# A change to a kernel

A Trainium2 kernel in raw Bass. Each change is traced through the code before it is run; then its result is given, and at the end why.

## The inputs

From the reference program:

~~~python
kernel_name = 'mk_lm_tower_d1_tok_ids1024_r4_fb086f'
~~~

The reference program's inputs, by name, type and shape:

~~~text
x: int32 [8, 1024]
L0_tok_token_table: float32 [12500, 128]
L0_tok_op_table: float32 [10, 128]
L0_tok_var_table: float32 [10, 128]
L0_tok_const_table: float32 [10, 128]
L0_tok_struct_table: float32 [10, 128]
L0_tok_special_table: float32 [12460, 128]
L0_attn_W_Q: float32 [8, 256, 32]
L0_attn_W_K: float32 [8, 256, 32]
L0_attn_W_V: float32 [8, 256, 32]
L0_attn_W_G: float32 [256, 256]
L0_attn_W_O: float32 [256, 256]
L0_attn_gn_weight: float32 [256]
L0_attn_gn_bias: float32 [256]
L0_ffn_rhs: float32 [256, 256]
~~~

## The kernel

This version passes the check below.

~~~python
from contextlib import ExitStack
import numpy as np
import concourse.bass as bass
from concourse import mybir
P = 128
BATCH, SEQ = 8, 1024
D = 256
HEADS, HD = 8, 32
PT = SEQ // P
TILES = BATCH * PT
KC = D // P
HG = 2
HPG = HEADS // HG
LAST = 4
LEAD = 2
HEAD = LAST + 2
EPS = 1e-5
ROUND = 1.5 * 2.0 ** 23
QMAX = 127.0
ALU = mybir.AluOpType
ACT = mybir.ActivationFunctionType
F32 = mybir.dt.float32
BF16 = mybir.dt.bfloat16
I32 = mybir.dt.int32
AX = mybir.AxisListType
def live(it, o):
    return not isinstance(it, int) or 0 <= 8 * it + o < TILES
def wait(eng, sem, count):
    if not isinstance(count, int) or count > 0:
        eng.wait_ge(sem, count)
def wait_apart(eng, past, *waits):
    counts = [(sem, n if isinstance(n, int) else eng.to_reg(n)) for sem, n in waits]
    eng.wait_ge(past, 1)
    for sem, n in counts:
        wait(eng, sem, n)
def slots(eng, slot):
    for o in range(HEAD):
        slot(0, o)
    with eng.Fori(0, BATCH - 1) as it:
        for o in range(HEAD, HEAD + PT):
            slot(it, o)
    for o in range(TILES - PT + HEAD, TILES + LAST):
        slot(0, o)
def build(nc, ids, table, cos_t, sin_t, w_qk, w_v, w_g, w_o, gn, rhs, ident_d, mean_d, out):
    with ExitStack() as ctx:
        def sb(name, shape, dt=F32):
            return ctx.enter_context(nc.sbuf_tensor(name, shape, dt))
        def psum(name, shape, dt=F32):
            return ctx.enter_context(nc.psum_tensor(name, shape, dt))
        def sem(name):
            return ctx.enter_context(nc.semaphore(name))
        bank_qk = psum("bank_qk", [P, 2 * D])
        bank_vg = psum("bank_vg", [P, 2, D])
        ps_s = [psum(f"bank_s{g}", [P, HPG, P]) for g in range(HG)]
        bank_kv = psum("bank_kv", [P, D])
        bank_y = psum("bank_y", [P, D])
        ps_qkt = psum("bank_qkt", [P, 4, P])
        bank_o = psum("bank_o", [P, 2, D])
        ps_qk, ps_var = bank_qk, bank_qk[:, 0:D]
        ps_v, ps_g = bank_vg[:, 0, :], bank_vg[:, 1, :]
        ps_xt = ps_s[0][:, 0:KC, :].rearrange("p c n -> p (c n)")
        ps_qt = ps_s[1][:, 0:KC, :].rearrange("p c n -> p (c n)")
        ps_kv, ps_yt = bank_kv[:, :], bank_y[:, :]
        ps_out, ps_acc = bank_o[:, 0, :], bank_o[:, 1, :]
        ids_sb = sb("ids_sb", [P, TILES], I32)
        cos_sb = sb("cos_sb", [P, PT, 2 * D])
        sin_sb = sb("sin_sb", [P, PT, 2 * D])
        wqk_sb = sb("wqk_sb", [P, KC, 2 * D])
        wv_sb = sb("wv_sb", [P, KC, D])
        wg_sb = sb("wg_sb", [P, KC, D])
        wo_sb = sb("wo_sb", [P, KC, D])
        gn_sb = sb("gn_sb", [P, 4])
        rhs_sb = sb("rhs_sb", [P, KC, D])
        ident = sb("ident", [P, P])
        head_mean = sb("head_mean", [P, P])
        ones = sb("ones", [P, P])
        eps_col = sb("eps_col", [P, 1])
        neg_half = sb("neg_half", [P, 1])
        pool_eps = sb("pool_eps", [P, 1])
        wv_mean = sb("wv_mean", [P, KC * HEADS])
        rq_amax = sb("rq_amax", [P, 2])
        rq_scale = sb("rq_scale", [P, 2])
        rq_inv = sb("rq_inv", [P, 2])
        rq_t = sb("rq_t", [P, 2, D])
        rq_row = sb("rq_row", [P, 2, P])
        rhs_q = sb("rhs_q", [P, KC, D], BF16)
        rhs_scale = sb("rhs_scale", [P, D])
        idx = sb("idx", [P, PT], I32)
        h0 = sb("h0", [P, PT, D])
        stats1 = sb("stats1", [P, 6])
        mv1 = sb("mv1", [P, 2])
        ve1 = sb("ve1", [P, 1])
        rstd1 = sb("rstd1", [P, 1])
        xhat = sb("xhat", [P, D])
        xT = sb("xT", [P, 2, KC, P])
        rot_a = sb("rot_a", [P, 2 * D])
        rot_b = sb("rot_b", [P, 2 * D])
        qk_rot = sb("qk_rot", [P, 2, 2 * D])
        v_sb = sb("v_sb", [P, 4, D])
        g_abs = sb("g_abs", [P, D])
        g_exp = sb("g_exp", [P, D])
        g_log = sb("g_log", [P, D])
        sig_log = sb("sig_log", [P, D])
        sig = sb("sig", [P, D])
        gate = sb("gate", [P, 4, HG, P])
        qbd = sb("qbd", [P, 4, HG, HPG, P])
        kT = sb("kT", [P, 2, HG, P])
        sT = sb("sT", [P, 2, HG, HPG, P])
        state = sb("state", [P, 2, HG, P])
        y2 = sb("y2", [P, D])
        ln_var = sb("ln_var", [P, D])
        y_rstd = sb("y_rstd", [P, HG, P])
        y_scaled = sb("y_scaled", [P, HG, P])
        zT = sb("zT", [P, 2, HG, P])
        h2 = sb("h2", [P, 2, D])
        stats2 = sb("stats2", [P, 6])
        mv2 = sb("mv2", [P, 2])
        ve2 = sb("ve2", [P, 1])
        rstd2 = sb("rstd2", [P, 1])
        x2 = sb("x2", [P, D])
        amax = sb("amax", [P, 1])
        x2_scale = sb("x2_scale", [P, 2])
        x2_inv = sb("x2_inv", [P, 1])
        q_cut = sb("q_cut", [P, D])
        q_big = sb("q_big", [P, D])
        qT = sb("qT", [P, KC, P], BF16)
        deq = sb("deq", [P, 2, D])
        res = sb("res", [P, PT, D])
        loaded_ids = sem("loaded_ids")
        loaded = sem("loaded")
        loaded_tab = [sem("loaded_tab0"), sem("loaded_tab1")]
        setup_dve = sem("setup_dve")
        setup_pe = sem("setup_pe")
        setup_pool = sem("setup_pool")
        idx_ready = sem("idx_ready")
        gathered = [sem(f"gathered{p}") for p in range(PT)]
        stored = [sem(f"stored{p}") for p in range(PT)]
        stats1_done = sem("stats1_done")
        mv1_done = sem("mv1_done")
        ve1_done = sem("ve1_done")
        rstd1_done = sem("rstd1_done")
        xhat_done = sem("xhat_done")
        xt_done = sem("xt_done")
        xt_copied = sem("xt_copied")
        qk_done = sem("qk_done")
        vg_done = sem("vg_done")
        rot_a_done = sem("rot_a_done")
        rot_b_done = sem("rot_b_done")
        rot_added = sem("rot_added")
        v_copied = sem("v_copied")
        g_abs_done = sem("g_abs_done")
        g_exp_done = sem("g_exp_done")
        g_log_done = sem("g_log_done")
        sig_log_done = sem("sig_log_done")
        sig_done = sem("sig_done")
        gate_done = sem("gate_done")
        qkt_done = sem("qkt_done")
        qkt_copied = sem("qkt_copied")
        s_done = [sem(f"s_done{g}") for g in range(HG)]
        s_copied = [sem(f"s_copied{g}") for g in range(HG)]
        s_masked = [sem(f"s_masked{g}") for g in range(HG)]
        kv_done = sem("kv_done")
        state_done = sem("state_done")
        y_done = sem("y_done")
        y2_done = sem("y2_done")
        var_done = sem("var_done")
        ln_done = sem("ln_done")
        y_rstd_done = sem("y_rstd_done")
        y_scaled_done = sem("y_scaled_done")
        z_done = sem("z_done")
        out_done = sem("out_done")
        h2_done = sem("h2_done")
        stats2_done = sem("stats2_done")
        mv2_done = sem("mv2_done")
        ve2_done = sem("ve2_done")
        rstd2_done = sem("rstd2_done")
        x2_done = sem("x2_done")
        amax_done = sem("amax_done")
        scale_done = sem("scale_done")
        inv_done = sem("inv_done")
        cut_done = sem("cut_done")
        q_done = sem("q_done")
        qt_done = sem("qt_done")
        qt_copied = sem("qt_copied")
        acc_done = sem("acc_done")
        deq_done = sem("deq_done")
        res_done = sem("res_done")
        N_LOADS = 8
        block = ctx.enter_context(nc.Block())
        @block.sync
        def _(sp):
            sp.dma_start(ids_sb[:, :], ids).then_inc(loaded_ids, 16)
            for dst, src in ((ident[:, :], ident_d), (rhs_sb[:, :, :], rhs), (wv_sb[:, :, :], w_v),
                             (wqk_sb[:, :, :], w_qk), (wg_sb[:, :, :], w_g), (gn_sb[:, :], gn),
                             (head_mean[:, :], mean_d), (wo_sb[:, :, :], w_o)):
                sp.dma_start(dst, src).then_inc(loaded, 16)
            for half in range(2):
                part = slice(half * PT // 2, (half + 1) * PT // 2)
                sp.dma_start(cos_sb[:, part, :], cos_t[:, part, :]).then_inc(loaded_tab[half], 16)
                sp.dma_start(sin_sb[:, part, :], sin_t[:, part, :]).then_inc(loaded_tab[half], 16)
            def slot(it, o):
                f = o - LAST
                if live(it, f):
                    wait(sp, res_done, 8 * it + f + 1)
                    sp.dma_start(out[bass.ds((8 * it + f) * P, P), :], res[:, f % PT, :])\
                      .then_inc(stored[f % PT], 16)
            slots(sp, slot)
            for p in range(PT):
                sp.wait_ge(stored[p], 16 * BATCH)
        @block.gpsimd
        def _(pool):
            nc.gpsimd.memset(neg_half[:, :], -0.5).then_inc(setup_pool, 1)
            nc.gpsimd.memset(pool_eps[:, :], EPS).then_inc(setup_pool, 1)
            pool.wait_ge(loaded_ids, 16)
            pool.wait_ge(setup_pool, 2)
            def gather(it, o):
                p = o % PT
                wait(pool, h2_done, 8 * it + o - PT + 1)
                nc.gpsimd.tensor_copy(idx[:, p:p + 1], ids_sb[:, bass.ds(8 * it + o, 1)])\
                  .then_inc(idx_ready, 1)
                wait_apart(pool, setup_pool, (idx_ready, 8 * it + o + 1))
                pool.indirect_dma_start(h0[:, p, :], None, table,
                                        bass.IndirectOffsetOnAxis(ap=idx[:, p:p + 1], axis=0))\
                    .then_inc(gathered[p], 16)
            def norm1(it, a):
                wait(pool, mv1_done, 8 * it + a + 1)
                wait(pool, rstd1_done, 8 * it + a)
                nc.gpsimd.tensor_tensor(ve1[:, :], mv1[:, 1:2], pool_eps[:, :], ALU.add)\
                  .then_inc(ve1_done, 1)
                wait(pool, ve1_done, 8 * it + a + 1)
                wait(pool, xhat_done, 8 * it + a)
                nc.gpsimd.tensor_tensor(rstd1[:, :], ve1[:, :], neg_half[:, :], ALU.pow)\
                  .then_inc(rstd1_done, 1)
            def slot(it, o):
                if live(it, o + LEAD):
                    gather(it, o + LEAD)
                if live(it, o + 1):
                    norm1(it, o + 1)
                b, c, e, f = o, o - 1, o - 3, o - LAST
                if live(it, b):
                    wait(pool, rot_b_done, 8 * it + b + 1)
                    wait(pool, y_done, 8 * it + b - 2)
                    nc.gpsimd.tensor_tensor(qk_rot[:, b % 2, :], rot_a[:, :], rot_b[:, :], ALU.add)\
                      .then_inc(rot_added, 1)
                if live(it, e):
                    wait(pool, mv2_done, 8 * it + e + 1)
                    wait(pool, rstd2_done, 8 * it + e)
                    nc.gpsimd.tensor_tensor(ve2[:, :], mv2[:, 1:2], pool_eps[:, :], ALU.add)\
                      .then_inc(ve2_done, 1)
                    wait(pool, ve2_done, 8 * it + e + 1)
                    wait(pool, x2_done, 8 * it + e)
                    nc.gpsimd.tensor_tensor(rstd2[:, :], ve2[:, :], neg_half[:, :], ALU.pow)\
                      .then_inc(rstd2_done, 1)
                if live(it, c):
                    for g in range(HG):
                        wait_apart(pool, setup_pool, (s_copied[g], 8 * it + c + 1))
                        sg = sT[:, c % 2, g, :, :]
                        nc.gpsimd.affine_select(out=sg, in_=sg, compare_op=ALU.is_ge, fill=0.0, base=0,
                                                pattern=[[0, HPG], [1, P]], channel_multiplier=-1)\
                          .then_inc(s_masked[g], 1)
                if live(it, f):
                    wait(pool, deq_done, 8 * it + f + 1)
                    if live(it, f - 2):
                        wait(pool, stored[(f - 2) % PT], 16 * (it + (f - 2) // PT + 1))
                    nc.gpsimd.tensor_tensor(res[:, f % PT, :], deq[:, f % 2, :], h2[:, f % 2, :],
                                            ALU.add).then_inc(res_done, 1)
            for o in range(LEAD):
                gather(0, o)
            norm1(0, 0)
            slots(pool, slot)
        @block.vector
        def _(dve):
            n = [0]
            def step(ins):
                n[0] += 1
                ins.then_inc(setup_dve, 1)
                dve.wait_ge(setup_dve, n[0])
            def layer_stats1(it, a):
                wait(dve, gathered[a % PT], 16 * (it + a // PT) + 16)
                wait(dve, mv1_done, 8 * it + a)
                nc.vector.bn_stats(stats1[:, :], h0[:, a % PT, :]).then_inc(stats1_done, 1)
            def layer_aggr1(it, a):
                wait_apart(dve, setup_dve, (stats1_done, 8 * it + a + 1), (ve1_done, 8 * it + a),
                           (xhat_done, 8 * it + a))
                nc.vector.bn_aggr(mv1[:, :], stats1[:, :]).then_inc(mv1_done, 1)
            def normalise1(it, a):
                wait(dve, rstd1_done, 8 * it + a + 1)
                wait(dve, xt_done, 8 * it + a)
                nc.vector.tensor_scalar(xhat[:, :], h0[:, a % PT, :], mv1[:, 0:1], rstd1[:, :],
                                        ALU.subtract, ALU.mult).then_inc(xhat_done, 1)
            step(nc.vector.memset(eps_col[:, :], EPS))
            step(nc.vector.memset(ones[:, :], 1.0))
            for r in range(4):
                step(nc.vector.memset(qbd[:, r, :, :, :], 0.0))
            dve.wait_ge(loaded, 16 * N_LOADS)
            wv = wv_sb[:, :, :].rearrange("p c (h d) -> p (c h) d", d=HD)
            step(nc.vector.tensor_reduce(wv_mean[:, :], wv, AX.X, ALU.add))
            step(nc.vector.tensor_scalar(wv_mean[:, :], wv_mean[:, :], 1.0 / HD, None, ALU.mult))
            step(nc.vector.tensor_tensor(wv, wv, wv_mean[:, :].unsqueeze(2).to_broadcast([P, KC * HEADS, HD]),
                                         ALU.subtract))
            dve.wait_ge(setup_pe, 1)
            for m in range(2):
                step(nc.vector.tensor_reduce(rq_amax[:, m:m + 1], ps_s[m][:, 0:2, :], AX.XY, ALU.max,
                                             apply_absolute_value=True))
            step(nc.vector.tensor_scalar(rq_scale[:, :], rq_amax[:, :], 1e-12, 1.0 / QMAX, ALU.max, ALU.mult))
            step(nc.vector.reciprocal(rq_inv[:, :], rq_scale[:, :]))
            for m in range(2):
                rt = rq_t[:, m, :]
                step(nc.vector.tensor_scalar(rt, ps_s[m][:, 0:2, :].rearrange("p a b -> p (a b)"),
                                             rq_inv[:, m:m + 1], QMAX, ALU.mult, ALU.min))
                step(nc.vector.tensor_scalar(rt, rt, -QMAX, ROUND, ALU.max, ALU.add))
                step(nc.vector.tensor_scalar(rt, rt, ROUND, None, ALU.subtract))
                step(nc.vector.tensor_scalar(rq_row[:, m, :], ones[:, :], rq_scale[:, m:m + 1], None, ALU.mult))
            setup_quant = n[0]
            dve.wait_ge(setup_pe, 2)
            for c in range(KC):
                step(nc.vector.tensor_copy(rhs_q[:, c, :], ps_s[c][:, 2:4, :].rearrange("p a b -> p (a b)")))
            step(nc.vector.tensor_copy(rhs_scale[:, :], ps_qkt[:, 0:2, :].rearrange("p a b -> p (a b)")))
            nc.setup_marks = (setup_quant, n[0])
            def slot(it, o):
                a, b, c, d, e, f = o + 1, o, o - 1, o - 2, o - 3, o - LAST
                t = 8 * it
                if live(it, f):
                    wait(dve, acc_done, t + f + 1)
                    wait(dve, res_done, t + f - 1)
                    nc.vector.scalar_tensor_tensor(deq[:, f % 2, :], ps_acc, x2_scale[:, f % 2:f % 2 + 1],
                                                   rhs_scale[:, :], ALU.mult, ALU.mult).then_inc(deq_done, 1)
                if live(it, a):
                    layer_stats1(it, a)
                if live(it, c):
                    wait(dve, g_log_done, t + c + 1)
                    wait(dve, sig_done, t + c)
                    nc.vector.scalar_tensor_tensor(sig_log[:, :], ps_g, 0.0, g_log[:, :],
                                                   ALU.min, ALU.subtract).then_inc(sig_log_done, 1)
                if live(it, b):
                    wait(dve, qk_done, t + b + 1)
                    wait(dve, rot_added, t + b)
                    nc.vector.tensor_tensor(rot_a[:, :], ps_qk[:, :], cos_sb[:, b % PT, :], ALU.mult)\
                      .then_inc(rot_a_done, 1)
                if live(it, a):
                    layer_aggr1(it, a)
                if live(it, b):
                    swapped = ps_qk[:, :].rearrange("p (h s e) -> p h s e", s=2, e=HD // 2)[:, :, ::-1, :]
                    nc.vector.tensor_tensor(
                        rot_b[:, :].rearrange("p (h s e) -> p h s e", s=2, e=HD // 2), swapped,
                        sin_sb[:, b % PT, :].rearrange("p (h s e) -> p h s e", s=2, e=HD // 2),
                        ALU.mult).then_inc(rot_b_done, 1)
                if live(it, e):
                    wait(dve, out_done, t + e + 1)
                    wait(dve, res_done, t + e - 1)
                    nc.vector.tensor_tensor(h2[:, e % 2, :], ps_out, h0[:, e % PT, :], ALU.add)\
                      .then_inc(h2_done, 1)
                    wait(dve, h2_done, t + e + 1)
                    wait(dve, mv2_done, t + e)
                    nc.vector.bn_stats(stats2[:, :], h2[:, e % 2, :]).then_inc(stats2_done, 1)
                if live(it, c):
                    wait(dve, sig_done, t + c + 1)
                    wait(dve, z_done, t + c - 3)
                    nc.vector.tensor_tensor(gate[:, c % 4, :, :].rearrange("p g n -> p (g n)"), ps_g,
                                            sig[:, :], ALU.mult).then_inc(gate_done, 1)
                if live(it, a):
                    normalise1(it, a)
                if live(it, e):
                    wait_apart(dve, setup_dve, (stats2_done, t + e + 1), (x2_done, t + e))
                    nc.vector.bn_aggr(mv2[:, :], stats2[:, :]).then_inc(mv2_done, 1)
                if live(it, e):
                    wait(dve, rstd2_done, t + e + 1)
                    wait(dve, cut_done, t + e)
                    nc.vector.tensor_scalar(x2[:, :], h2[:, e % 2, :], mv2[:, 0:1], rstd2[:, :],
                                            ALU.subtract, ALU.mult).then_inc(x2_done, 1)
                if live(it, e):
                    wait(dve, x2_done, t + e + 1)
                    wait(dve, scale_done, t + e)
                    nc.vector.tensor_reduce(amax[:, :], x2[:, :], AX.X, ALU.max,
                                            apply_absolute_value=True).then_inc(amax_done, 1)
                if live(it, e):
                    wait(dve, amax_done, t + e + 1)
                    wait(dve, deq_done, t + e - 1)
                    nc.vector.tensor_scalar(x2_scale[:, e % 2:e % 2 + 1], amax[:, :], 1e-12, 1.0 / QMAX,
                                            ALU.max, ALU.mult).then_inc(scale_done, 1)
                    wait(dve, scale_done, t + e + 1)
                    wait(dve, cut_done, t + e)
                    nc.vector.reciprocal(x2_inv[:, :], x2_scale[:, e % 2:e % 2 + 1]).then_inc(inv_done, 1)
                    wait(dve, inv_done, t + e + 1)
                    wait(dve, q_done, t + e)
                    nc.vector.tensor_scalar(q_cut[:, :], x2[:, :], x2_inv[:, :], QMAX, ALU.mult, ALU.min)\
                      .then_inc(cut_done, 1)
                    wait(dve, cut_done, t + e + 1)
                    wait(dve, qt_done, t + e)
                    nc.vector.tensor_scalar(q_big[:, :], q_cut[:, :], -QMAX, ROUND, ALU.max, ALU.add)\
                      .then_inc(q_done, 1)
                if live(it, d):
                    wait(dve, y_rstd_done, t + d + 1)
                    wait(dve, z_done, t + d)
                    for g in range(HG):
                        ins = nc.vector.scalar_tensor_tensor(y_scaled[:, g, :], ps_yt[:, g * P:g * P + P],
                                                             gn_sb[:, g:g + 1], y_rstd[:, g, :],
                                                             ALU.mult, ALU.mult)
                    ins.then_inc(y_scaled_done, 1)
                    wait(dve, y_scaled_done, t + d + 1)
                    wait(dve, out_done, t + d - 1)
                    for g in range(HG):
                        ins = nc.vector.scalar_tensor_tensor(zT[:, d % 2, g, :], y_scaled[:, g, :],
                                                             gn_sb[:, 2 + g:3 + g], gate[:, d % 4, g, :],
                                                             ALU.add, ALU.mult)
                    ins.then_inc(z_done, 1)
                if live(it, c) and c % PT < PT - 1:
                    u = 7 * (it + c // PT) + c % PT
                    wait(dve, kv_done, u + 1)
                    wait(dve, y_done, t + c)
                    new = state[:, (c + 1) % 2, :, :].rearrange("p g n -> p (g n)")
                    if c % PT == 0:
                        nc.vector.tensor_copy(new, ps_kv).then_inc(state_done, 1)
                    else:
                        wait(dve, state_done, u)
                        nc.vector.tensor_tensor(new, ps_kv, state[:, c % 2, :, :].rearrange("p g n -> p (g n)"),
                                                ALU.add).then_inc(state_done, 1)
            layer_stats1(0, 0)
            layer_aggr1(0, 0)
            normalise1(0, 0)
            dve.wait_ge(loaded_tab[0], 32)
            dve.wait_ge(loaded_tab[1], 32)
            slots(dve, slot)
        setup_quant, setup_all = nc.setup_marks
        @block.tensor
        def _(pe):
            pe.wait_ge(loaded, 16 * N_LOADS)
            for m in range(2):
                for c in range(KC):
                    ins = pe.transpose(ps_s[m][:, c, :], rhs_sb[:, c, m * P:m * P + P], ident[:, :])
            ins.then_inc(setup_pe, 1)
            pe.wait_ge(setup_dve, setup_quant)
            for c in range(KC):
                for m in range(2):
                    pe.transpose(ps_s[c][:, 2 + m, :], rq_t[:, m, c * P:c * P + P], ident[:, :])
            for m in range(2):
                ins = pe.transpose(ps_qkt[:, m, :], rq_row[:, m, :], ident[:, :])
            ins.then_inc(setup_pe, 1)
            pe.wait_ge(setup_dve, setup_all)
            def transpose_x(it, a):
                wait(pe, xhat_done, 8 * it + a + 1)
                wait(pe, s_copied[0], 8 * it + a - 1)
                for c in range(KC):
                    ins = pe.transpose(ps_xt[:, c * P:c * P + P], xhat[:, c * P:c * P + P], ident[:, :])
                ins.then_inc(xt_done, 1)
            def slot(it, o):
                a, b, c, d, e = o + 1, o, o - 1, o - 2, o - 3
                t = 8 * it
                if live(it, b):
                    wait(pe, xt_copied, t + b + 1)
                    wait(pe, ln_done, t + b - 2)
                    for k in range(KC):
                        ins = pe.matmul(ps_qk[:, :], xT[:, b % 2, k, :], wqk_sb[:, k, :],
                                        start=(k == 0), stop=(k == KC - 1))
                    ins.then_inc(qk_done, 1)
                if live(it, e):
                    wait(pe, z_done, t + e + 1)
                    wait(pe, deq_done, t + e)
                    for k in range(KC):
                        ins = pe.matmul(ps_out, zT[:, e % 2, k, :], wo_sb[:, k, :],
                                        start=(k == 0), stop=(k == KC - 1))
                    ins.then_inc(out_done, 1)
                if live(it, d):
                    wait(pe, y_scaled_done, t + d)
                    if d % PT:
                        wait(pe, state_done, 7 * (it + d // PT) + d % PT)
                    for g in range(HG):
                        wait(pe, s_masked[g], t + d + 1)
                        parts = [(v_sb[:, d % 4, g * P:g * P + P], sT)]
                        if d % PT:
                            parts.append((state[:, d % 2, g, :], qbd))
                        for n, (left, right) in enumerate(parts):
                            for h in range(HPG):
                                moving = right[:, d % 2, g, h, :] if right is sT else right[:, d % 4, g, h, :]
                                ins = pe.matmul(ps_yt[h * HD:h * HD + HD, g * P:g * P + P],
                                                left[:, h * HD:h * HD + HD], moving,
                                                start=(n == 0), stop=(n == len(parts) - 1))
                    ins.then_inc(y_done, 1)
                if live(it, b):
                    wait(pe, gate_done, t + b)
                    for k in range(KC):
                        ins = pe.matmul(ps_v, xT[:, b % 2, k, :], wv_sb[:, k, :],
                                        start=(k == 0), stop=(k == KC - 1))
                if live(it, d):
                    wait(pe, y2_done, t + d + 1)
                    if live(it, b):
                        wait(pe, rot_b_done, t + b + 1)
                    pe.matmul(ps_var, head_mean[:, :], y2[:, :], start=True, stop=True).then_inc(var_done, 1)
                if live(it, b):
                    for m in range(HG):
                        for k in range(KC):
                            ins = pe.matmul(ps_g[:, m * P:m * P + P], wg_sb[:, k, m * P:m * P + P],
                                            xT[:, b % 2, k, :], start=(k == 0), stop=(k == KC - 1))
                    ins.then_inc(vg_done, 1)
                if live(it, c):
                    wait(pe, qkt_copied, t + c + 1)
                    for g in range(HG):
                        if g == 0 and live(it, b):
                            wait(pe, xt_copied, t + b + 1)
                        if g == 1:
                            wait(pe, qt_copied, t + c - 2)
                        wait(pe, s_copied[g], t + c)
                        pe.matmul(ps_s[g][:, :, :].rearrange("p h n -> p (h n)"), kT[:, c % 2, g, :],
                                  qbd[:, c % 4, g, :, :].rearrange("p h n -> p (h n)"),
                                  start=True, stop=True).then_inc(s_done[g], 1)
                    if c % PT < PT - 1:
                        u = 7 * (it + c // PT) + c % PT
                        wait(pe, v_copied, t + c + 1)
                        wait(pe, state_done, u)
                        for g in range(HG):
                            ins = pe.matmul(ps_kv[:, g * P:g * P + P],
                                            qk_rot[:, c % 2, D + g * P:D + g * P + P],
                                            v_sb[:, c % 4, g * P:g * P + P], start=True, stop=True)
                        ins.then_inc(kv_done, 1)
                if live(it, a):
                    transpose_x(it, a)
                if live(it, e):
                    wait(pe, q_done, t + e + 1)
                    if live(it, c):
                        wait(pe, s_copied[1], t + c + 1)
                    for k in range(KC):
                        ins = pe.transpose(ps_qt[:, k * P:k * P + P], q_big[:, k * P:k * P + P], ident[:, :])
                    ins.then_inc(qt_done, 1)
                if live(it, e):
                    wait(pe, qt_copied, t + e + 1)
                    wait(pe, h2_done, t + e + 1)
                    for k in range(KC):
                        ins = pe.matmul(ps_acc, qT[:, k, :], rhs_q[:, k, :], start=(k == 0), stop=(k == KC - 1))
                    ins.then_inc(acc_done, 1)
                if live(it, b):
                    wait(pe, rot_added, t + b + 1)
                    wait(pe, qkt_copied, t + b)
                    for m in range(4):
                        ins = pe.transpose(ps_qkt[:, m, :], qk_rot[:, b % 2, m * P:m * P + P], ident[:, :])
                    ins.then_inc(qkt_done, 1)
            transpose_x(0, 0)
            slots(pe, slot)
        @block.scalar
        def _(act):
            nc.scalar.preload_act_table_set("natural_log_exp_and_others")
            act.wait_ge(setup_dve, setup_all)
            def copy_xt(it, a):
                wait(act, xt_done, 8 * it + a + 1)
                wait(act, vg_done, 8 * it + a - 1)
                nc.scalar.copy(xT[:, a % 2, :, :].rearrange("p c n -> p (c n)"), ps_xt)\
                  .then_inc(xt_copied, 1)
            def slot(it, o):
                a, b, c, d, e = o + 1, o, o - 1, o - 2, o - 3
                t = 8 * it
                if live(it, c):
                    wait(act, vg_done, t + c + 1)
                    wait(act, g_exp_done, t + c)
                    nc.scalar.activation(g_abs[:, :], ps_g, ACT.Abs).then_inc(g_abs_done, 1)
                    wait(act, g_abs_done, t + c + 1)
                    wait(act, g_log_done, t + c)
                    nc.scalar.activation(g_exp[:, :], g_abs[:, :], ACT.Exp, scale=-1.0).then_inc(g_exp_done, 1)
                    wait(act, g_exp_done, t + c + 1)
                    wait(act, sig_log_done, t + c)
                    nc.scalar.activation(g_log[:, :], g_exp[:, :], ACT.Ln, bias=1.0).then_inc(g_log_done, 1)
                    wait(act, sig_log_done, t + c + 1)
                    wait(act, gate_done, t + c)
                    nc.scalar.activation(sig[:, :], sig_log[:, :], ACT.Exp).then_inc(sig_done, 1)
                if live(it, d):
                    wait(act, y_done, t + d + 1)
                    wait(act, var_done, t + d)
                    nc.scalar.activation(y2[:, :], ps_yt, ACT.Square).then_inc(y2_done, 1)
                if live(it, d):
                    wait(act, var_done, t + d + 1)
                    wait(act, y_rstd_done, t + d)
                    nc.scalar.activation(ln_var[:, :], ps_var, ACT.Ln, bias=eps_col[:, :]).then_inc(ln_done, 1)
                    wait(act, ln_done, t + d + 1)
                    wait(act, y_scaled_done, t + d)
                    nc.scalar.activation(y_rstd[:, :, :].rearrange("p g n -> p (g n)"), ln_var[:, :], ACT.Exp,
                                         scale=-0.5).then_inc(y_rstd_done, 1)
                def copy_scores(g):
                    wait(act, s_done[g], t + c + 1)
                    wait(act, y_done, t + c - 1)
                    nc.scalar.copy(sT[:, c % 2, g, :, :], ps_s[g][:, :, :]).then_inc(s_copied[g], 1)
                if live(it, b):
                    wait(act, vg_done, t + b + 1)
                    wait(act, y_done, t + b - 3)
                    nc.scalar.copy(v_sb[:, b % 4, :], ps_v).then_inc(v_copied, 1)
                if live(it, c):
                    copy_scores(0)
                if live(it, c):
                    copy_scores(1)
                if live(it, a):
                    copy_xt(it, a)
                if live(it, e):
                    wait(act, qt_done, t + e + 1)
                    wait(act, acc_done, t + e)
                    nc.scalar.activation(qT[:, :, :].rearrange("p c n -> p (c n)"), ps_qt, ACT.Copy,
                                         bias=-ROUND).then_inc(qt_copied, 1)
                if live(it, b):
                    wait(act, qkt_done, t + b + 1)
                    wait(act, y_done, t + b - 3)
                    for h in range(HPG):
                        rows = slice(h * HD, h * HD + HD)
                        nc.scalar.copy(qbd[rows, b % 4, :, h, :], ps_qkt[rows, 0:2, :])
                    wait(act, s_done[1], t + b - 1)
                    nc.scalar.copy(kT[:, b % 2, :, :], ps_qkt[:, 2:4, :]).then_inc(qkt_copied, 1)
            copy_xt(0, 0)
            slots(act, slot)
def rotation_tables():
    f = np.float32
    half = HD // 2
    pos = np.arange(SEQ, dtype=f)
    scale_vec = (np.arange(0, HD, 2, dtype=f) + f(0.4 * HD)) / f(1.4 * HD)
    inv_freq = f(1.0) / f(10000.0) ** (np.arange(half, dtype=f) / f(half))
    ang = (pos[:, None] * inv_freq[None, :]).astype(np.float64)
    gamma = f(1.0) - np.exp(np.linspace(np.log(1.0 / 32), np.log(1.0 / 128), HEADS).astype(f))
    log_amp = (np.log(scale_vec.astype(np.float64))[None, None, :] / 128.0
               + np.log(gamma.astype(np.float64))[None, :, None]) * pos[:, None, None].astype(np.float64)
    cos_t = np.empty((SEQ, 2, HEADS, 2, half))
    sin_t = np.empty((SEQ, 2, HEADS, 2, half))
    for m, sign in enumerate((1.0, -1.0)):
        amp = np.exp(sign * log_amp)
        cos_t[:, m, :, 0, :] = cos_t[:, m, :, 1, :] = amp * np.cos(ang)[:, None, :]
        sin_t[:, m, :, 1, :] = amp * np.sin(ang)[:, None, :]
        sin_t[:, m, :, 0, :] = -sin_t[:, m, :, 1, :]
    def lay(x):
        return np.ascontiguousarray(x.reshape(PT, P, 2 * D).transpose(1, 0, 2)).astype(f)
    return lay(cos_t), lay(sin_t)
def kernel(x, L0_tok_token_table, L0_tok_op_table, L0_tok_var_table, L0_tok_const_table, L0_tok_struct_table,
           L0_tok_special_table, L0_attn_W_Q, L0_attn_W_K, L0_attn_W_V, L0_attn_W_G, L0_attn_W_O,
           L0_attn_gn_weight, L0_attn_gn_bias, L0_ffn_rhs):
    import concourse.bacc as bacc
    from concourse.bass_utils import run_bass_kernel_spmd
    def arr(a):
        return np.asarray(a)
    def rows(w):
        return np.ascontiguousarray(w.reshape(KC, P, -1).transpose(1, 0, 2))
    def heads(w, pairs):
        w = arr(w).transpose(1, 0, 2)
        if pairs:
            w = w.reshape(D, HEADS, HD // 2, 2).transpose(0, 1, 3, 2)
        return w.reshape(D, HEADS * HD)
    category = np.concatenate([arr(t) for t in (L0_tok_op_table, L0_tok_var_table, L0_tok_const_table,
                                                L0_tok_struct_table, L0_tok_special_table)], axis=0)
    cos_t, sin_t = rotation_tables()
    arrays = {
        "ids": np.ascontiguousarray(arr(x).reshape(TILES, P).T),
        "table": np.concatenate([arr(L0_tok_token_table), category], axis=1),
        "cos_t": cos_t,
        "sin_t": sin_t,
        "w_qk": rows(np.concatenate([heads(L0_attn_W_Q, True), heads(L0_attn_W_K, True)], axis=1)),
        "w_v": rows(heads(L0_attn_W_V, False)),
        "w_g": rows(arr(L0_attn_W_G)),
        "w_o": rows(arr(L0_attn_W_O)),
        "gn": np.ascontiguousarray(np.concatenate([arr(L0_attn_gn_weight).reshape(HG, P),
                                                   arr(L0_attn_gn_bias).reshape(HG, P)], axis=0).T),
        "rhs": rows(arr(L0_ffn_rhs)),
        "ident": np.eye(P, dtype=np.float32),
        "head_mean": np.kron(np.eye(HPG), np.full((HD, HD), 1.0 / HD)).astype(np.float32),
    }
    nc = bacc.Bacc("TRN2", target_bir_lowering=False, num_devices=1)
    args = [nc.dram_tensor(f"in_{n}", a.shape, mybir.dt.from_np(a.dtype), kind="ExternalInput").ap()
            for n, a in arrays.items()]
    out = nc.dram_tensor("out", (TILES * P, D), F32, kind="ExternalOutput").ap()
    build(nc, *args, out)
    r = run_bass_kernel_spmd(nc, [{f"in_{n}": a for n, a in arrays.items()}], core_ids=[0])
    return r.results[0]["out"].reshape(BATCH, SEQ, D)
~~~

## The check

Each version is built for the chip and then run in the instruction-level simulator with its race detector on. The run must end, and the outputs must be finite and agree with the reference within bounds. A version can fail by a data race, a semaphore race, a deadlock, NaN or inf, wrong values, a read of memory that it has not written, or a refusal by the build. The simulator fills memory that was never written with NaN and refuses most reads of bytes that still belong to an earlier tile.

## Change 1, to the kernel above

~~~diff
--- before.py
+++ after.py
@@ -96,7 +96,7 @@
         rot_a = sb("rot_a", [P, 2 * D])
         rot_b = sb("rot_b", [P, 2 * D])
         qk_rot = sb("qk_rot", [P, 2, 2 * D])
-        v_sb = sb("v_sb", [P, 4, D])
+        vg_sb = sb("vg_sb", [P, 4, 2, D])
         g_abs = sb("g_abs", [P, D])
         g_exp = sb("g_exp", [P, D])
         g_log = sb("g_log", [P, D])
@@ -147,7 +147,7 @@
         rot_a_done = sem("rot_a_done")
         rot_b_done = sem("rot_b_done")
         rot_added = sem("rot_added")
-        v_copied = sem("v_copied")
+        vg_copied = sem("vg_copied")
         g_abs_done = sem("g_abs_done")
         g_exp_done = sem("g_exp_done")
         g_log_done = sem("g_log_done")
@@ -320,18 +320,8 @@
             def slot(it, o):
                 a, b, c, d, e, f = o + 1, o, o - 1, o - 2, o - 3, o - LAST
                 t = 8 * it
-                if live(it, f):
-                    wait(dve, acc_done, t + f + 1)
-                    wait(dve, res_done, t + f - 1)
-                    nc.vector.scalar_tensor_tensor(deq[:, f % 2, :], ps_acc, x2_scale[:, f % 2:f % 2 + 1],
-                                                   rhs_scale[:, :], ALU.mult, ALU.mult).then_inc(deq_done, 1)
                 if live(it, a):
                     layer_stats1(it, a)
-                if live(it, c):
-                    wait(dve, g_log_done, t + c + 1)
-                    wait(dve, sig_done, t + c)
-                    nc.vector.scalar_tensor_tensor(sig_log[:, :], ps_g, 0.0, g_log[:, :],
-                                                   ALU.min, ALU.subtract).then_inc(sig_log_done, 1)
                 if live(it, b):
                     wait(dve, qk_done, t + b + 1)
                     wait(dve, rot_added, t + b)
@@ -353,16 +343,16 @@
                     wait(dve, h2_done, t + e + 1)
                     wait(dve, mv2_done, t + e)
                     nc.vector.bn_stats(stats2[:, :], h2[:, e % 2, :]).then_inc(stats2_done, 1)
-                if live(it, c):
-                    wait(dve, sig_done, t + c + 1)
-                    wait(dve, z_done, t + c - 3)
-                    nc.vector.tensor_tensor(gate[:, c % 4, :, :].rearrange("p g n -> p (g n)"), ps_g,
-                                            sig[:, :], ALU.mult).then_inc(gate_done, 1)
                 if live(it, a):
                     normalise1(it, a)
                 if live(it, e):
                     wait_apart(dve, setup_dve, (stats2_done, t + e + 1), (x2_done, t + e))
                     nc.vector.bn_aggr(mv2[:, :], stats2[:, :]).then_inc(mv2_done, 1)
+                if live(it, c):
+                    wait(dve, g_log_done, t + c + 1)
+                    wait(dve, sig_done, t + c)
+                    nc.vector.scalar_tensor_tensor(sig_log[:, :], vg_sb[:, c % 4, 1, :], 0.0, g_log[:, :],
+                                                   ALU.min, ALU.subtract).then_inc(sig_log_done, 1)
                 if live(it, e):
                     wait(dve, rstd2_done, t + e + 1)
                     wait(dve, cut_done, t + e)
@@ -373,6 +363,11 @@
                     wait(dve, scale_done, t + e)
                     nc.vector.tensor_reduce(amax[:, :], x2[:, :], AX.X, ALU.max,
                                             apply_absolute_value=True).then_inc(amax_done, 1)
+                if live(it, f):
+                    wait(dve, acc_done, t + f + 1)
+                    wait(dve, res_done, t + f - 1)
+                    nc.vector.scalar_tensor_tensor(deq[:, f % 2, :], ps_acc, x2_scale[:, f % 2:f % 2 + 1],
+                                                   rhs_scale[:, :], ALU.mult, ALU.mult).then_inc(deq_done, 1)
                 if live(it, e):
                     wait(dve, amax_done, t + e + 1)
                     wait(dve, deq_done, t + e - 1)
@@ -404,6 +399,11 @@
                                                              gn_sb[:, 2 + g:3 + g], gate[:, d % 4, g, :],
                                                              ALU.add, ALU.mult)
                     ins.then_inc(z_done, 1)
+                if live(it, c):
+                    wait(dve, sig_done, t + c + 1)
+                    wait(dve, z_done, t + c - 3)
+                    nc.vector.tensor_tensor(gate[:, c % 4, :, :].rearrange("p g n -> p (g n)"), vg_sb[:, c % 4, 1, :],
+                                            sig[:, :], ALU.mult).then_inc(gate_done, 1)
                 if live(it, c) and c % PT < PT - 1:
                     u = 7 * (it + c // PT) + c % PT
                     wait(dve, kv_done, u + 1)
@@ -444,7 +444,7 @@
                     ins = pe.transpose(ps_xt[:, c * P:c * P + P], xhat[:, c * P:c * P + P], ident[:, :])
                 ins.then_inc(xt_done, 1)
             def slot(it, o):
-                a, b, c, d, e = o + 1, o, o - 1, o - 2, o - 3
+                a, b, c, d, e, f = o + 1, o, o - 1, o - 2, o - 3, o - LAST
                 t = 8 * it
                 if live(it, b):
                     wait(pe, xt_copied, t + b + 1)
@@ -466,7 +466,7 @@
                         wait(pe, state_done, 7 * (it + d // PT) + d % PT)
                     for g in range(HG):
                         wait(pe, s_masked[g], t + d + 1)
-                        parts = [(v_sb[:, d % 4, g * P:g * P + P], sT)]
+                        parts = [(vg_sb[:, d % 4, 0, g * P:g * P + P], sT)]
                         if d % PT:
                             parts.append((state[:, d % 2, g, :], qbd))
                         for n, (left, right) in enumerate(parts):
@@ -476,8 +476,15 @@
                                                 left[:, h * HD:h * HD + HD], moving,
                                                 start=(n == 0), stop=(n == len(parts) - 1))
                     ins.then_inc(y_done, 1)
-                if live(it, b):
-                    wait(pe, gate_done, t + b)
+                if live(it, f):
+                    wait(pe, qt_copied, t + f + 1)
+                    if live(it, e):
+                        wait(pe, h2_done, t + e + 1)
+                    for k in range(KC):
+                        ins = pe.matmul(ps_acc, qT[:, k, :], rhs_q[:, k, :], start=(k == 0), stop=(k == KC - 1))
+                    ins.then_inc(acc_done, 1)
+                if live(it, b):
+                    wait(pe, vg_copied, t + b)
                     for k in range(KC):
                         ins = pe.matmul(ps_v, xT[:, b % 2, k, :], wv_sb[:, k, :],
                                         start=(k == 0), stop=(k == KC - 1))
@@ -505,15 +512,21 @@
                                   start=True, stop=True).then_inc(s_done[g], 1)
                     if c % PT < PT - 1:
                         u = 7 * (it + c // PT) + c % PT
-                        wait(pe, v_copied, t + c + 1)
+                        wait(pe, vg_copied, t + c + 1)
                         wait(pe, state_done, u)
                         for g in range(HG):
                             ins = pe.matmul(ps_kv[:, g * P:g * P + P],
                                             qk_rot[:, c % 2, D + g * P:D + g * P + P],
-                                            v_sb[:, c % 4, g * P:g * P + P], start=True, stop=True)
+                                            vg_sb[:, c % 4, 0, g * P:g * P + P], start=True, stop=True)
                         ins.then_inc(kv_done, 1)
                 if live(it, a):
                     transpose_x(it, a)
+                if live(it, b):
+                    wait(pe, rot_added, t + b + 1)
+                    wait(pe, qkt_copied, t + b)
+                    for m in range(4):
+                        ins = pe.transpose(ps_qkt[:, m, :], qk_rot[:, b % 2, m * P:m * P + P], ident[:, :])
+                    ins.then_inc(qkt_done, 1)
                 if live(it, e):
                     wait(pe, q_done, t + e + 1)
                     if live(it, c):
@@ -521,18 +534,6 @@
                     for k in range(KC):
                         ins = pe.transpose(ps_qt[:, k * P:k * P + P], q_big[:, k * P:k * P + P], ident[:, :])
                     ins.then_inc(qt_done, 1)
-                if live(it, e):
-                    wait(pe, qt_copied, t + e + 1)
-                    wait(pe, h2_done, t + e + 1)
-                    for k in range(KC):
-                        ins = pe.matmul(ps_acc, qT[:, k, :], rhs_q[:, k, :], start=(k == 0), stop=(k == KC - 1))
-                    ins.then_inc(acc_done, 1)
-                if live(it, b):
-                    wait(pe, rot_added, t + b + 1)
-                    wait(pe, qkt_copied, t + b)
-                    for m in range(4):
-                        ins = pe.transpose(ps_qkt[:, m, :], qk_rot[:, b % 2, m * P:m * P + P], ident[:, :])
-                    ins.then_inc(qkt_done, 1)
             transpose_x(0, 0)
             slots(pe, slot)
         @block.scalar
@@ -548,22 +549,20 @@
                 a, b, c, d, e = o + 1, o, o - 1, o - 2, o - 3
                 t = 8 * it
                 if live(it, c):
-                    wait(act, vg_done, t + c + 1)
+                    wait(act, vg_copied, t + c + 1)
                     wait(act, g_exp_done, t + c)
-                    nc.scalar.activation(g_abs[:, :], ps_g, ACT.Abs).then_inc(g_abs_done, 1)
+                    nc.scalar.activation(g_abs[:, :], vg_sb[:, c % 4, 1, :], ACT.Abs).then_inc(g_abs_done, 1)
                     wait(act, g_abs_done, t + c + 1)
                     wait(act, g_log_done, t + c)
                     nc.scalar.activation(g_exp[:, :], g_abs[:, :], ACT.Exp, scale=-1.0).then_inc(g_exp_done, 1)
-                    wait(act, g_exp_done, t + c + 1)
-                    wait(act, sig_log_done, t + c)
-                    nc.scalar.activation(g_log[:, :], g_exp[:, :], ACT.Ln, bias=1.0).then_inc(g_log_done, 1)
-                    wait(act, sig_log_done, t + c + 1)
-                    wait(act, gate_done, t + c)
-                    nc.scalar.activation(sig[:, :], sig_log[:, :], ACT.Exp).then_inc(sig_done, 1)
                 if live(it, d):
                     wait(act, y_done, t + d + 1)
                     wait(act, var_done, t + d)
                     nc.scalar.activation(y2[:, :], ps_yt, ACT.Square).then_inc(y2_done, 1)
+                if live(it, c):
+                    wait(act, g_exp_done, t + c + 1)
+                    wait(act, sig_log_done, t + c)
+                    nc.scalar.activation(g_log[:, :], g_exp[:, :], ACT.Ln, bias=1.0).then_inc(g_log_done, 1)
                 if live(it, d):
                     wait(act, var_done, t + d + 1)
                     wait(act, y_rstd_done, t + d)
@@ -579,18 +578,18 @@
                 if live(it, b):
                     wait(act, vg_done, t + b + 1)
                     wait(act, y_done, t + b - 3)
-                    nc.scalar.copy(v_sb[:, b % 4, :], ps_v).then_inc(v_copied, 1)
+                    wait(act, gate_done, t + b - 3)
+                    nc.scalar.copy(vg_sb[:, b % 4, :, :], bank_vg[:, :, :]).then_inc(vg_copied, 1)
                 if live(it, c):
                     copy_scores(0)
                 if live(it, c):
                     copy_scores(1)
                 if live(it, a):
                     copy_xt(it, a)
-                if live(it, e):
-                    wait(act, qt_done, t + e + 1)
-                    wait(act, acc_done, t + e)
-                    nc.scalar.activation(qT[:, :, :].rearrange("p c n -> p (c n)"), ps_qt, ACT.Copy,
-                                         bias=-ROUND).then_inc(qt_copied, 1)
+                if live(it, c):
+                    wait(act, sig_log_done, t + c + 1)
+                    wait(act, gate_done, t + c)
+                    nc.scalar.activation(sig[:, :], sig_log[:, :], ACT.Exp).then_inc(sig_done, 1)
                 if live(it, b):
                     wait(act, qkt_done, t + b + 1)
                     wait(act, y_done, t + b - 3)
@@ -599,6 +598,11 @@
                         nc.scalar.copy(qbd[rows, b % 4, :, h, :], ps_qkt[rows, 0:2, :])
                     wait(act, s_done[1], t + b - 1)
                     nc.scalar.copy(kT[:, b % 2, :, :], ps_qkt[:, 2:4, :]).then_inc(qkt_copied, 1)
+                if live(it, e):
+                    wait(act, qt_done, t + e + 1)
+                    wait(act, acc_done, t + e)
+                    nc.scalar.activation(qT[:, :, :].rearrange("p c n -> p (c n)"), ps_qt, ACT.Copy,
+                                         bias=-ROUND).then_inc(qt_copied, 1)
             copy_xt(0, 0)
             slots(act, slot)
 def rotation_tables():
~~~

### Trace

1. The diff, in order.
 - `v_sb` [P,4,D] becomes `vg_sb` [P,4,2,D]. This adds 4 KiB per partition.
 - Semaphore `v_copied` becomes `vg_copied`.
 - DVE: `deq(f)` moves from the slot head to after `amax(e)`. `sig_log(c)` moves after the second `bn_aggr` and reads `vg_sb`. `gate(c)` moves after `z(d)` and reads `vg_sb`.
 - PE: `f` is defined. The `ps_acc` matmul leaves block `e` at the slot end and becomes a block `f` after the y matmuls. The v matmul waits `vg_copied` instead of `gate_done`. Reads of v are renamed. The qk transposes move ahead of the q transposes.
 - ACT: `g_abs` reads `vg_sb`. `g_log` moves after `y2`. One copy takes the whole of `bank_vg`, with an added `gate_done` wait. `sig` moves after `copy_xt`. The `qT` copy moves to the end.

2. Space and legality of the new operands. The larger buffers per partition are cos and sin at 16 KiB each, weights at 4+2+2+2 KiB, `qbd` at 16 KiB, `h0` and `res` at 8 KiB each, `sT` at 8 KiB and `vg_sb` at 8 KiB. With the rest, mostly 1 to 4 KiB each, the total stays well below the roughly 208 KiB usable. The copy `vg_sb[:, b % 4, :, :]` from `bank_vg[:, :, :]` has shape [P,2,256] on both sides, is fp32, and reads one 2 KiB bank from ScalarE. That is legal.

3. Is `bank_vg` whole when it is copied? ACT waits `vg_done, t + b + 1`, which is incremented by the last g matmul. The v matmuls of item b precede it on PE, and the Trainium skill's TensorE page says matmuls complete in program order. Both halves are written. For item 0 this is `vg_done >= 1`.

4. Is `bank_vg` overwritten too early? The next v matmul has `wait(pe, vg_copied, t + b)`. In slot 1 it waits for 1, the copy of item 0. No engine reads `ps_g` in PSUM any more apart from that copy, so losing the `gate_done` wait leaves nothing exposed.

5. Reuse of `vg_sb[b % 4]`. In slot 4 the copy of item 4 overwrites item 0. It waits `y_done >= 1` (PE read of v) and `gate_done >= 1` (DVE read of g). `sig_log(0)` precedes `gate(0)`, and `gate(0)` waits on `sig_done`, which follows `g_abs(0)`. The kv matmul of item 0 ran in slot 1, before `y(0)` in slot 2 on PE. All readers are covered.

6. Does `z(d)` still see `gate(d)` on the same engine? Formerly `gate(c)` stood before `z(d)` and its wait on `sig_done` carried `gate_done` of item d. Now in slot 2 `z(0)` reads `gate[0]`, written in slot 1, and the `sig_done >= 2` wait comes later. Directly before `z(0)`, however, stands `wait(dve, y_scaled_done, t + d + 1)`. The `y_scaled(0)` instructions are later on DVE than `gate(0)`, and VectorE is strict FIFO by the Trainium skill, with each op draining before the next starts. Semaphore completion of a later DVE op covers `gate(0)`, which finished long before. Nothing is exposed.

7. The sigmoid chain. `g_abs(c)` waits `vg_copied, t + c + 1`, so in slot 1 it waits for 1, produced by ACT in slot 0. `g_log(c)` waits `g_exp_done`. `sig_log(c)` waits `g_log_done`. `sig(c)` waits `sig_log_done` and the old `gate_done, t + c`. Could the late `sig` block DVE in a circle? `sig(c)` follows `copy_xt(a)`, which needs `normalise1(a)`. That stands earlier on DVE than `gate(c)`. The v copy of b needs PE's g matmul, which needs `var(d)`, which needs `y2(d)` and `rot_b(b)`, both earlier. There is no circle here.

8. The moved transposes. `ps_qkt` waits `rot_added, t + b + 1` and `qkt_copied, t + b`, as before. The qT copy on ACT now follows `kT(b)`. PE issues the qkt transposes before the q transposes, so the two orders agree. `ps_s[1]` is protected in the next slot by `qt_copied, t + c - 2`: in slot 4, c = 3, the count is 1, which is item 0 from slot 3.

9. The accumulation block, run by hand. In slot 3, e = 0 and f = -1. The out matmul waits `deq_done, 0`, which `wait` skips. `h2(0)`, `x2(0)` and `q_big(0)` follow, then the q transposes and `qt_copied = 1`. The old code issued acc(0) at the end of slot 3. Now `if live(it, f)` is false, so `acc_done` stays 0 at the end of slot 3.

10. Slot 4: e = 1, f = 0. PE's order is qk(4), then block e, then y(2), then block f. Block e is unchanged: `wait(pe, z_done, t + e + 1)` and `wait(pe, deq_done, t + e)`. So out(1) waits `deq_done >= 1`. Question: who can make it 1? Only DVE's `deq(0)`, behind `wait(dve, acc_done, t + f + 1)`, which is `acc_done >= 1`. `acc_done` is incremented only after the `ps_acc` matmul in block f, and that stands behind out(1) in PE's own stream. PE waits for an increment that depends on a PE instruction it has not reached.

11. Could another increment meet the wait? `deq_done` has one source, as has `acc_done`, and no setup instruction touches either. `live(it, f)` with f = 0 is true only in slot 4. DVE also stops: in slot 4 `h2(1)` waits `out_done >= 2`, and `deq(0)` is placed behind it. Even without that, `acc_done` is 0. The circle does not depend on timing.

12. Could something fail before slot 4? In slots 0 to 3, `deq` is not live on DVE and `x2_scale` is guarded by `deq_done, t + e - 1`, which is not positive. `ps_out` of item 0 is read by `h2(0)` and no matmul touches `bank_o` afterwards. `gate`, `sig`, `g_exp` and `g_log` keep their reuse waits. `ps_var` keeps `rot_b_done`, and the slot-4 qk matmul waits `ln_done, 2`. No earlier fault appears.

13. Weighing. Steps 3 to 8 close on the printed waits. Steps 9 to 11 give a certain circle in slot 4, still in the straight-line head: out(1) waits for deq(0), deq(0) waits for acc(0), and acc(0) is queued after out(1). The expected result is that PE stops for ever with `deq_done` at 0, and every other engine stalls behind it.

Verdict before the run: it deadlocks (chance of passing: 2 in 100).

### Result

The version deadlocked.

~~~text
DeadlockException: Deadlock detected!
simulate(): machine quiescent with 14 timeline(s) still parked — deadlock:
  Core 0: PE waits for DVE, DVE waits for PE.
  The program has branches, so an instruction said to be still to come may never run.
  Core 0: PE is stuck at I-2025 (Matmult, kernel.py:460): deq_done (Sem175) is 0 and must be >= 1. DVE I-953 (TensorScalarPtr, kernel.py:369) would add 1, but comes 13 instructions after I-932, where DVE is stuck; 15 more instructions would add to it.
  Core 0: DVE is stuck at I-932 (TensorTensor, kernel.py:341): out_done (Sem160) is 1 and must be >= 2. PE I-2026 (Matmult, kernel.py:460) would add 1, but comes 1 instruction after I-2025, where PE is stuck; 14 more instructions would add to it.
  Core 0: ACT is stuck at I-3071 (EventSemaphore, just before kernel.py:561): y_done (Sem153) is 2 and must be >= 3. PE I-2046 (Matmult, kernel.py:475) would add 1, but comes 18 instructions after I-2025, where PE is stuck; 13 more instructions would add to it.
  Core 0: SP is stuck at I-66 (DMACopy, kernel.py:205): res_done (Sem176) is 0 and must be >= 1. PL I-309 (TensorTensor, kernel.py:265) would add 1, but comes 8 instructions after I-297, where PL is stuck; 15 more instructions would add to it.
  Core 0: PL is stuck at I-297 (EventSemaphore, just before kernel.py:248): mv2_done (Sem163) is 1 and must be >= 2. DVE I-942 (BNS
~~~

## Why change 1 failed

Another version passed the same check. Against the failing version:

~~~diff
--- before.py
+++ after.py
@@ -455,7 +455,7 @@
                     ins.then_inc(qk_done, 1)
                 if live(it, e):
                     wait(pe, z_done, t + e + 1)
-                    wait(pe, deq_done, t + e)
+                    wait(pe, deq_done, t + e - 1)
                     for k in range(KC):
                         ins = pe.matmul(ps_out, zT[:, e % 2, k, :], wo_sb[:, k, :],
                                         start=(k == 0), stop=(k == KC - 1))
~~~

In slot 4, e = 1 and f = 0. PE first reaches the output projection of item 1, behind `wait(pe, deq_done, t + e)`, which asks for 1. Only DVE's `deq(0)` can supply that, and it waits `acc_done, t + f + 1`, also 1. Change 1 moved the `ps_acc` matmul of item 0 from near the end of slot 3 into `if live(it, f)`, which PE issues after that projection. DVE is already held earlier, at `h2(1)`, with `out_done` at 1 and 2 needed. The message names this pair: PE at I-2025 with `deq_done` 0, DVE at I-932.

The passing kernel has the same wait. There `acc(e)` stood near the end of the slot, with only the qk transposes behind it, so `acc(0)` was queued before `out(1)`.

The repair asks for `t + e - 1`, and it is a cure. The last accumulation issued before out(e) is now item e-2, whose `deq` gives a count of e-1. The read of `ps_out` is covered too: out(1) waits `z_done` 2, later on DVE than `h2(0)`, and later items follow an acc that waited `h2_done`.

The rule comes from the code: a wait on an in-order stream cannot be met by work queued behind it. A chip would hang as well (not run), since matmuls stay in program order on TensorE by the Trainium skill and no other instruction increments `acc_done`.

The trace in hindsight. The forecast was right. Step 10 decided it, on the slot hand-run begun in step 9: out(1) needs `deq_done` 1, while `acc_done` is raised only further down PE's stream. Step 11 also found DVE held at `h2(1)` for `out_done` 2, exactly as printed.

No step's conclusion is found false. One reason in step 6 is too strong: it says that each DVE op drains before the next starts, but the VectorE page it relies on adds that an op that is not held starts earlier and that the drain does not make a same-engine read-after-write safe. What carries step 6 is the wait on `y_scaled_done`, raised by a later DVE op, with other DVE ops between `gate(0)` and `z(0)`.

The result settles that nothing stopped the run before slot 4, as step 12 expected. The passing version, which differs only in the count, clears the reordered sigmoid chain and the reuse of `vg_sb` as far as the simulator checks them.

To carry over. When a block is moved to a later pipeline slot on an in-order engine, recompute by hand, for its first live trip, every wait on the same engine that depends on that block's result through another engine, and see whether the block is still queued ahead of it.
